# A change to a kernel

A Trainium2 kernel in raw Bass. Each change is traced through the code before it is run; then its result is given, and at the end why.

## The inputs

From the reference program:

~~~python
kernel_name = 'mk_xattn_seq_d1_seqx_r2_4d67ff'
_drawn_inputs = setup_inputs
def setup_inputs(seed: int=0):
    np.random.seed(seed)
    _w = jnp.asarray
    def _rec_inputs():
        import jax
        import jax.numpy as jnp
        _rk = jax.random.key(seed)
        x = -0.0002928 + 1 * jax.random.normal(jax.random.fold_in(_rk, 1), (8, 224, 512), jnp.float32)
        _lenS = 224 - jax.random.randint(jax.random.fold_in(_rk, 7), (8,), 0, max(1, 224 // 4) + 1, jnp.int32)
        _lenS2 = 750 - jax.random.randint(jax.random.fold_in(_rk, 8), (8,), 0, max(1, 750 // 4) + 1, jnp.int32)
        _ctx_1024P = jax.random.normal(jax.random.fold_in(_rk, 11), (8, 16, 512), jnp.float32)
        _ctx_1024c = jax.random.dirichlet(jax.random.fold_in(_rk, 511), 0.3 * jnp.ones((16,), jnp.float32), (8, 750))
        _ctx_1024t = jnp.einsum('bsk,bkd->bsd', _ctx_1024c, _ctx_1024P)
        _ctx_1024t = _ctx_1024t * jax.lax.rsqrt(jnp.mean(jnp.square(_ctx_1024t)) + 1e-12) * 0.953939
        ctx_1024 = -1.39393e-06 + 0.999914 * (_ctx_1024t + 0.3 * jax.random.normal(jax.random.fold_in(_rk, 611), (8, 750, 512), jnp.float32))
        return (x, ctx_1024)
    x, ctx_1024 = _rec_inputs()
    def _L0_xattn_setup():
        import jax, jax.numpy as jnp
        import numpy as np
        D_MODEL = 512
        HEADS = 16
        D_K = D_MODEL // HEADS
        key = jax.random.key(seed)
        ks = jax.random.split(key, 12)
        B, S = (2, 1024)
        s = 1.0 / np.sqrt(D_MODEL)
        return {'queries': jax.random.normal(ks[0], (B, S, D_MODEL), jnp.float32), 'keys': jax.random.normal(ks[1], (B, S, D_MODEL), jnp.float32), 'values': jax.random.normal(ks[2], (B, S, D_MODEL), jnp.float32), 'Wq': jax.random.normal(ks[3], (D_MODEL, D_MODEL), jnp.float32) * s, 'bq': jnp.zeros((D_MODEL,), jnp.float32), 'Wk': jax.random.normal(ks[4], (D_MODEL, D_MODEL), jnp.float32) * s, 'bk': jnp.zeros((D_MODEL,), jnp.float32), 'Wv': jax.random.normal(ks[5], (D_MODEL, D_MODEL), jnp.float32) * s, 'bv': jnp.zeros((D_MODEL,), jnp.float32), 'Wo': jax.random.normal(ks[6], (D_MODEL, D_MODEL), jnp.float32) * s, 'bo': jnp.zeros((D_MODEL,), jnp.float32), 'gamma': jnp.ones((D_MODEL,), jnp.float32), 'beta': jnp.zeros((D_MODEL,), jnp.float32)}
    _L0_xattn_all = _L0_xattn_setup()
    _L0_xattn_in = {k: v for k, v in _L0_xattn_all.items() if k in ('Wq', 'bq', 'Wk', 'bk', 'Wv', 'bv', 'Wo', 'bo', 'gamma', 'beta')}
    del _L0_xattn_all
    return {'x': x, 'ctx_1024': ctx_1024, 'L0_xattn_Wq': _L0_xattn_in['Wq'], 'L0_xattn_bq': _L0_xattn_in['bq'], 'L0_xattn_Wk': _L0_xattn_in['Wk'], 'L0_xattn_bk': _L0_xattn_in['bk'], 'L0_xattn_Wv': _L0_xattn_in['Wv'], 'L0_xattn_bv': _L0_xattn_in['bv'], 'L0_xattn_Wo': _L0_xattn_in['Wo'], 'L0_xattn_bo': _L0_xattn_in['bo'], 'L0_xattn_gamma': _L0_xattn_in['gamma'], 'L0_xattn_beta': _L0_xattn_in['beta']}
def setup_inputs(seed=0):
    import zlib
    import numpy as np
    out = dict(_drawn_inputs(seed))
    spreads = {'L0_xattn_bq': (0.0, 0.422),
     'L0_xattn_bk': (0.0, 0.8),
     'L0_xattn_bv': (0.0, 0.1),
     'L0_xattn_bo': (0.0, 0.1),
     'L0_xattn_gamma': (1.0, 0.2),
     'L0_xattn_beta': (0.0, 0.1)}
    factors = {}
    for name, (base, spread) in spreads.items():
        noise = np.random.default_rng([zlib.crc32(name.encode()), seed]).standard_normal(out[name].shape)
        drawn = base * np.exp(spread * noise) if base else spread * noise
        out[name] = jnp.asarray(drawn.astype(out[name].dtype))
    for name, factor in factors.items():
        out[name] = (out[name] * factor).astype(out[name].dtype)
    return out
~~~

## The kernel

This version passes the check below. Parts that the changes do not touch are left out, as marked.

~~~python
from contextlib import ExitStack
import concourse.bass as bass
from concourse import mybir
F32 = mybir.dt.float32
F16 = mybir.dt.float16
ALU = mybir.AluOpType
ACT = mybir.ActivationFunctionType
AX = mybir.AxisListType
WSCALE = 16.0
DMA = 16
def build(nc, x, ctx_tokens, Wq, bq, Wk, bk, Wv, bv, Wo, bo, gamma, beta, out):
    B, NQ, D = x.shape
    NK = ctx_tokens.shape[1]
    HEADS = 16
    DK = D // HEADS
    P = 128
    DT = D // P
    QP = NQ // 2
    KT = 6
    KP = NK // KT
    KH = NK // 2
    HG = P // DK
    UNITS = HEADS // HG
    UNIT = 2 * HG
    STEPS = UNIT * UNITS
    LAST = B - 1
    SCORE_SCALE = 1.0 / (WSCALE * WSCALE * float(DK) ** 0.5)
    SPLIT_ROWS = ((0, 0), (1, 0), (0, 1))
# ... lines 29 to 68 stand in the diff
        known = isinstance(b, int)
        found = dict(OWN) if not known or b < B else {}
        found.update(NEXT if not known or b < LAST else {})
        found.update(OUTPUT if not known or b > 0 else {})
        return found
    def is_last(u):
        return isinstance(u, int) and u == NU - 1
    def vector_sums(n):
        return isinstance(n, int) and n in VECTOR_HEADS
    def sums_on_gpsimd(n):
        return n - sum(i < n for i in VECTOR_HEADS) if isinstance(n, int) else n
    def has_next(b):
        return NEXT.items() <= tasks_of(b).items()
    def has_output(b):
        return OUTPUT.items() <= tasks_of(b).items()
    def iteration_tasks(b):
        found, splits = {}, 0
        for place, (s, t) in enumerate(sorted(tasks_of(b).items())):
            found[s] = (t, place, splits)
            splits += t[0] in SPLIT_KINDS
        return found
    def tasks_before(b):
        if isinstance(b, int):
            return PRO + sum(len(tasks_of(i)) for i in range(b))
        return PRO - len(OUTPUT) + (len(OWN) + len(NEXT) + len(OUTPUT)) * b
# ... lines 94 to 104 stand in the diff
        def psum(name, shape):
# ... lines 106 to 116 stand in the diff
        ctx_in = sb("ctx_in", [P, KT, D])
        x_in = sb("x_in", [P, 2, D])
        ctxT = sb("ctxT", [P, 2, DT, NK], F16)
        xT = sb("xT", [P, 2, DT, NQ], F16)
        KQ = NK + NQ
        Kc, Qc = slice(0, NK), slice(NK, KQ)
        parts = sb("parts", [P, UNITS, 2, KQ], F16)
        stacks = sb("stacks", [STACK_ROWS + HG, UNITS, HG, KQ], F16)
        v = [sb(f"v{p}", [P, KT, D]) for p in range(2)]
# ... lines 126 to 132 stand in the diff
        ones = sb("ones", [P, DK])
        recip = sb("recip", [P, NQ])
        attn_sums = sb("attn_sums", [P, 2, NQ])
        attn = sb("attn", [P, NQ])
# ... lines 137 to 142 left out
        rstd = sb("rstd", [P, 2])
        eps = sb("eps", [P, 1])
        minus_half = sb("minus_half", [P, 1])
        bias_rows = y[0:3 * DT, 0, 0:P]
# ... lines 147 to 153 stand in the diff
        stacked = [[sem(f"stacked{g}_{h}") for h in range(HG)] for g in range(UNITS)]
        stored = sem("stored")
        scores_ready, maxima_turned, scoresT_ready = sem("scores_ready"), sem("maxima_turned"), sem("scoresT_ready")
# ... lines 157 to 163 stand in the diff
        stats_ready, mean_ready, centered, bias_ready = sem("stats_ready"), sem("mean_ready"), sem("centered"), sem("bias_ready")
        ones_ready, ident_zero, ident_ready = sem("ones_ready"), sem("ident_zero"), sem("ident_ready")
        pick_zero, pick_ready = sem("pick_zero"), sem("pick_ready")
        pair_sums_ready, two_sums_ready, head_sums_ready = sem("pair_sums_ready"), sem("two_sums_ready"), sem("head_sums_ready")
        const_ready, resid_ready, var_eps_ready, rstd_ready = sem("const_ready"), sem("resid_ready"), sem("var_eps_ready"), sem("rstd_ready")
        y_scaled, y_ready = sem("y_scaled"), sem("y_ready")
        def need(eng, s, value):
            if not isinstance(value, int) or value > 0:
                eng.wait_ge(s, value)
# ... lines 173 to 181 left out
        def unit_before(b, g, back):
            u = UNITS * b + g - back
            return u if not isinstance(u, int) or 0 <= u < NU else None
        def due(stage, b, s):
            if isinstance(b, int) and b == B:
                return [(u, u % UNITS) for u in TAIL if TAIL[u].get(stage) == s]
            back, at = STAGES[stage]
            u = unit_before(b, s // UNIT, back)
            return [(u, (s // UNIT - back) % UNITS)] if s % UNIT == at and u is not None else []
        def head_and_tiles(u, piece):
            if is_last(u):
                return piece % HG, piece // HG
# ... lines 194 to 199 stand in the diff
        def split_views(t, bank, part):
            kind = t[0]
            if kind == "ctxT":
                i = t[1]
# ... lines 204 to 209 left out
            g = t[1]
            if kind == "K":
                return parts[:, g, part, KH * t[2]:KH * t[2] + KH], bank[:, 0:KH], bias16["k"][:, g:g + 1]
            return parts[:, g, 1 - part, Qc], bank[:, 0:NQ], bias16["q"][:, g:g + 1]
# ... lines 214 to 223 stand in the diff
                sp.dma_start(resid[0:QP], dram(x, b).rearrange("(q p) d -> p q d", p=QP)).then_inc(resid_loaded, DMA)
            def fill_stack(g):
                for h in range(HG):
                    rows_of_h = slice(DK * h, DK * h + DK)
                    for r, (q_part, k_part) in enumerate(SPLIT_ROWS):
                        to = slice(DK * r, DK * r + DK)
                        if q_part != k_part:
                            sp.dma_start(stacks[to, g, h, :], parts[rows_of_h, g, k_part, :]).then_inc(stacked[g][h], DMA)
                        else:
                            sp.dma_start(stacks[to, g, h, Kc], parts[rows_of_h, g, k_part, Kc]).then_inc(stacked[g][h], DMA)
                            sp.dma_start(stacks[to, g, h, Qc], parts[rows_of_h, g, 1 - q_part, Qc]).then_inc(stacked[g][h], DMA)
            def store(b, q):
                sp.dma_start(dram(out, b).rearrange("(q p) d -> p q d", p=QP)[:, q], y[0:QP, q]).then_inc(stored, DMA)
# ... lines 237 to 248 stand in the diff
            load_w("v", Wv)
# ... lines 250 to 257 stand in the diff
            fill_stack(1)
            load_resid(0)
            def iteration(b, parity):
                tasks = iteration_tasks(b)
# ... lines 262 to 294 stand in the diff
        def _(pe):
            def project_output(q, bank, tiles, batch):
                for k in tiles:
                    if k == 0:
                        pe.wait_ge(attn_low_saved, UNITS * batch + UNITS - 1)
                    if k == UNITS - 1:
                        pe.wait_ge(attn_low_saved, UNITS * batch + UNITS)
                    for a, c in ((0, 0), (0, 1), (1, 0)):
                        last = nc.tensor.matmul(bank[0:QP, :], attn_parts[:, a, k, QP * q:QP * q + QP], wT["o"][:, c, k, :],
                                                start=(k == 0 and (a, c) == (0, 0)), stop=(k == UNITS - 1 and (a, c) == (1, 0)))
                return last
# ... lines 306 to 315 stand in the diff
                    pe.wait_ge(x_loaded, DMA * (batch + 1))
                    for k in range(DT):
                        last = nc.tensor.transpose(bank[:, QP * k:QP * k + QP], x_in[0:QP, t[1], P * k:P * k + P], ident[0:QP, 0:QP])
                elif kind == "W":
                    pe.wait_ge(w_loaded[t[1]], DMA)
                    for f in range(DT):
                        last = nc.tensor.transpose(bank[:, P * f:P * f + P], w_in[:, "qkvo".index(t[1]), f, P * t[2]:P * t[2] + P], ident[:])
                elif kind == "O":
                    last = project_output(t[1], bank, range(UNITS), batch)
                else:
                    first, n_mm = True, 3 * DT
                    for k in range(DT):
                        for a, c in ((0, 0), (0, 1), (1, 0)):
                            if kind == "K":
                                g, half = t[1], t[2]
                                dst, lhsT, rhs = bank[:, 0:KH], wT["k"][:, a, k, P * g:P * g + P], ctxT[:, c, k, KH * half:KH * half + KH]
                            elif kind == "Q":
                                g = t[1]
                                dst, lhsT, rhs = bank[:, 0:NQ], wT["q"][:, a, k, P * g:P * g + P], xT[:, c, k, :]
                            else:
                                i = t[1]
                                dst, lhsT, rhs = bank[0:KP, :], ctxT[:, a, k, KP * i:KP * i + KP], wT["v"][:, c, k, :]
                            n_mm -= 1
                            last = nc.tensor.matmul(dst, lhsT, rhs, start=first, stop=(n_mm == 0))
                            first = False
                last.then_inc(task_ready, 1)
            def scores(s, batch):
# ... lines 343 to 357 stand in the diff
                                               ident[0:QP, 0:QP])
                last.then_inc(maxima_turned, 1)
            def scores_keymajor(u, g, piece):
                h, j = head_and_tiles(u, piece)
# ... lines 362 to 367 left out
                for i in range(2):
                    k = 2 * j + i
                    last = nc.tensor.matmul(ps_scoresT[0:KP, piece % 2, NQ * i:NQ * i + NQ],
                                            stacks[:, g, h, KP * k:KP * k + KP], stacks[:, g, h, Qc],
                                            start=True, stop=True)
                last.then_inc(scoresT_ready, 1)
# ... lines 374 to 381 stand in the diff
                    c = DK * h
                    last = nc.tensor.matmul(ps_attn[c:c + DK, 0:NQ], v[of_batch][0:KP, k, P * g + c:P * g + c + DK],
                                            probsT[0:KP, g % 2, h, k, :], start=(k == 0), stop=(k == KT - 1),
                                            tile_position=(0, c))
                last.then_inc(attn_ready, 1)
# ... lines 387 to 400 stand in the diff
                if isinstance(u, int):
                    need(pe, last_sums_ready, sum(n < HG * (u + 1) for n in VECTOR_HEADS))
                for h in range(HG):
                    c = DK * h
                    last = nc.tensor.matmul(ps_attn[c:c + DK, SUMS:SUMS + NQ], ones[0:KP, :], head_sums[0:KP, g % 2, h, :],
                                            start=True, stop=True, tile_position=(0, c))
# ... lines 407 to 424 stand in the diff
            def iteration(b, parity):
                tasks = iteration_tasks(b)
                before = tasks_before(b)
                for s in range(STEPS):
                    g = s // UNIT
                    if has_step(b, s + 1):
                        scores((s + 1) % STEPS, b if s < STEPS - 1 else b + 1)
                    u = unit_before(b, g, 1)
                    if u is not None:
                        if s % UNIT == 0:
# ... lines 435 to 440 stand in the diff
                    for u, g_u in due("sum_keys", b, s):
                        sum_keys(u, g_u)
                    if isinstance(b, int) and b == B:
                        for k in range(KT):
                            if s == 4 + k:
# ... lines 446 to 460 stand in the diff
            def high_part(t, n, bank):
                if t[0] not in SPLIT_KINDS:
                    return
                act.wait_ge(task_ready, n + 1)
                dst, src, b16 = split_views(t, bank, 0)
                if b16 is not None:
                    nc.scalar.activation(dst, src, ACT.Identity, bias=b16).then_inc(high_saved, 1)
                else:
                    nc.scalar.activation(dst, src, ACT.Copy, scale=WSCALE if t[0] == "W" else 1.0).then_inc(high_saved, 1)
            def save_maxima(u, g):
                act.wait_ge(maxima_turned, u + 1)
                nc.scalar.activation(stacks[STACK_ROWS:STACK_ROWS + HG, g, :, Qc],
                                     ps_scoresT[0:HG, 0:1, 0:NQ].broadcast_to([HG, HG, NQ]),
                                     ACT.Copy, scale=1.0 / MAX_SCALE).then_inc(maxima_saved, 1)
            def exp(u, g, piece):
# ... lines 476 to 479 left out
                    need(act, pair_sums_ready, HG * (u - 1))
                nc.scalar.activation(probsT[0:KP, g % 2, h, 2 * j:2 * j + 2, :].rearrange("p k q -> p (k q)"),
                                     ps_scoresT[0:KP, piece % 2, 0:2 * NQ], ACT.Exp, scale=SCORE_SCALE).then_inc(probs_ready, 1)
# ... lines 483 to 489 stand in the diff
                if task_n is not None:
                    act.wait_ge(task_ready, task_n)
                nc.scalar.activation(attn_parts[:, 0, g, :], attn[:], ACT.Identity,
                                     bias=bias16["v"][:, g:g + 1]).then_inc(attn_high_saved, 1)
# ... lines 494 to 496 left out
                high_part(t, n, pro_banks[n % PRO_BANKS])
            def iteration(b, parity):
                tasks = iteration_tasks(b)
                before = tasks_before(b)
                for s in range(STEPS):
# ... lines 502 to 508 stand in the diff
                    if u is not None:
                        if s % UNIT == 0:
                            save_maxima(u, (g - 1) % UNITS)
# ... lines 512 to 518 left out
        def _(dve):
            def save_task(t, n, splits, bank, batch, parity):
                kind = t[0]
                if kind in SPLIT_KINDS:
                    dst, src, b16 = split_views(t, bank, 1)
                    high = split_views(t, bank, 0)[0]
                    dve.wait_ge(high_saved, splits + 1)
                    if kind == "W":
                        nc.vector.scalar_tensor_tensor(dst, src, WSCALE, high, ALU.mult, ALU.subtract).then_inc(task_saved, 1)
                    elif b16 is not None:
                        nc.vector.scalar_tensor_tensor(dst, src, b16, high, ALU.add, ALU.subtract).then_inc(task_saved, 1)
                    else:
                        nc.vector.tensor_tensor(dst, src, high, ALU.subtract).then_inc(task_saved, 1)
                elif kind == "V":
                    dve.wait_ge(task_ready, n + 1)
                    nc.vector.tensor_copy(v[parity][0:KP, t[1]], bank[0:KP, :]).then_inc(task_saved, 1)
                else:
                    q = t[1]
                    dve.wait_ge(task_ready, n + 1)
                    if q == 0:
                        dve.wait_ge(resid_ready, 2 * (batch + 1))
                    nc.vector.scalar_tensor_tensor(y[0:QP, q], bank[0:QP, :], 1.0 / (WSCALE * WSCALE), resid[0:QP, q],
                                                   ALU.mult, ALU.add).then_inc(task_saved, 1)
                    dve.wait_ge(task_saved, n + 1)
                    nc.vector.bn_stats(stats[0:QP, q], y[0:QP, q]).then_inc(stats_ready, 1)
            def mean_of(q):
                nc.vector.bn_aggr(mean_var[0:QP, q], stats[0:QP, q]).then_inc(mean_ready, 1)
            def center(q, batch):
                dve.wait_ge(rstd_ready, 2 * batch + q + 1)
                nc.vector.tensor_scalar(y[0:QP, q], y[0:QP, q], mean_var[0:QP, q, 0:1], rstd[0:QP, q:q + 1],
                                        ALU.subtract, ALU.mult).then_inc(centered, 1)
            def gamma_beta(q, batch):
                dve.wait_ge(centered, 2 * batch + q + 1)
# ... lines 552 to 567 stand in the diff
                dve.wait_ge(attn_copied, u + 1)
                nc.vector.reciprocal(recip[:, cols], attn_sums[:, 1, cols]).then_inc(recip_ready, 1)
            def scale_attn(u):
# ... lines 571 to 574 left out
            def sum_head(u, g, h):
                dve.wait_ge(probs_ready, PIECES * u + 3 * h + 3)
                nc.vector.tensor_reduce(head_sums[0:KP, g % 2, h, :], probsT[0:KP, g % 2, h].rearrange("p k q -> p q k"),
                                        AX.X, ALU.add).then_inc(last_sums_ready, 1)
# ... lines 579 to 582 left out
            nc.vector.memset(top[:], 0.0).then_inc(top_zero, 1)
            splits = 0
            for n, t in enumerate(prologue):
# ... lines 586 to 598 stand in the diff
                for s in range(STEPS):
                    T = STEPS * b + s
                    g = s // UNIT
# ... lines 602 to 615 stand in the diff
                            sum_head(u, (g - back) % UNITS, h)
                    for half in range(2):
                        for u, _ in due(("invert", half), b, s):
# ... lines 619 to 623 left out
                    last = isinstance(b, int) and b == B
                    wait_for_rstd = 4 if last else 3
# ... lines 626 to 632 left out
        def _(pool):
# ... lines 634 to 643 left out
            for g in range(UNITS):
                k_rows = stacks[STACK_ROWS:STACK_ROWS + HG, g, :, Kc]
                last = nc.gpsimd.affine_select(out=k_rows, in_=k_rows, compare_op=ALU.not_equal, fill=-MAX_SCALE,
# ... lines 647 to 714 left out
~~~

## The check

Each version is built for the chip and then run in the instruction-level simulator with its race detector on. The run must end, and the outputs must be finite and agree with the reference within bounds. A version can fail by a data race, a semaphore race, a deadlock, NaN or inf, wrong values, a read of memory that it has not written, or a refusal by the build. The simulator fills memory that was never written with NaN and refuses most reads of bytes that still belong to an earlier tile.

## Change 1, to the kernel above

~~~diff
--- before.py
+++ after.py
@@ -29,40 +29,40 @@
     STACK_ROWS = DK * len(SPLIT_ROWS)
     STACK_DMAS = 4
     CTX_PARTS = (slice(0, 112), slice(112, KP))
-    HALVES = 2 * STEPS
-    RING = 3
-    BANK = [i % RING for i in range(HALVES)]
-    BANK[-1] = 1
+    BANK_COLS = 512
+    RING = 2
     PIECES = 3 * HG
     WARM_UP = 8
     MAX_SCALE = 1024.0
     NU = B * UNITS
     VECTOR_HEADS = (HG * (NU - 1) - 2, HG * (NU - 1) - 1)
     assert QP * 2 == NQ and KP * KT == NK and UNITS % 2 == 0 and STACK_ROWS + HG <= P and KT == 6
-    OWN = {0: ("K", 2, 0), 1: ("V", 0), 2: ("K", 2, 1), 3: ("Q", 2), 4: ("K", 3, 0), 5: ("V", 1), 8: ("K", 3, 1),
-           9: ("V", 2), 11: ("V", 3), 12: ("Q", 3), 14: ("V", 4), 17: ("V", 5)}
-    NEXT = {6: ("ctxT", 0), 10: ("ctxT", 1), 13: ("ctxT", 2), 15: ("K", 0, 0), 16: ("K", 1, 0), 18: ("ctxT", 3),
-            19: ("ctxT", 4), 20: ("xT", 0), 21: ("ctxT", 5), 22: ("xT", 1), 23: ("K", 0, 1), 25: ("Q", 0),
-            27: ("K", 1, 1), 29: ("Q", 1)}
-    OUTPUT = {24: ("O", 0), 26: ("O", 1)}
-    assert all(len(t) % 2 == 0 for t in (OWN, NEXT, OUTPUT))
+    VISIT = 1
+    OWN = {0: ("K", 2, 1), 3: ("K", 3, 1), 4: ("Q", 2), 5: ("V", 3), 7: ("V", 4), 8: ("Q", 3), 11: ("V", 5)}
+    NEXT = {2: ("ctxT", 0), 6: ("ctxT", 1), 10: ("ctxT", 2), 12: ("xT", 0), 13: ("K", 0, 0), 14: ("ctxT", 3), 15: ("V", 0),
+            16: ("ctxT", 4), 19: ("K", 1, 0), 20: ("ctxT", 5), 22: ("V", 1), 23: ("xT", 1), 24: ("K", 0, 1), 26: ("Q", 0),
+            27: ("V", 2), 28: ("Q", 1), 29: ("K", 1, 1), 30: ("K", 2, 0), 31: ("K", 3, 0)}
+    OUTPUT = {18: ("O", 0), 21: ("O", 1)}
+    TASK_BANKS = 2
+    VISIT_BANK = VISIT % TASK_BANKS
+    EARLY_V = [t[1] for t in NEXT.values() if t[0] == "V"]
+    assert OWN.keys() | NEXT.keys() | OUTPUT.keys() == {s for s in range(STEPS) if s % UNIT != VISIT} and UNIT % TASK_BANKS == 0
     assert not OWN.keys() & NEXT.keys() and not (OWN.keys() | NEXT.keys()) & OUTPUT.keys()
     O_STEPS = sorted(OUTPUT)
-    STAGES = {**{("attend", k): (2, 2 + k) for k in range(KT)}, "sum_keys": (2, 7), "copy": (3, 0), ("invert", 0): (3, 1),
-              ("invert", 1): (3, 2), "scale": (3, 3), "high": (3, 4), "low": (3, 5)}
-    TAIL = {NU - 3: {"copy": 0, ("invert", 0): 1, ("invert", 1): 2, "scale": 3, "high": 4, "low": 5},
-            NU - 2: {**{("attend", k): max(k, 1) for k in range(KT)}, "sum_keys": 5, "copy": 6, ("invert", 0): 7, ("invert", 1): 8,
+    STAGES = {**{("attend", k): (2, VISIT) for k in range(KT)}, "sum_keys": (2, VISIT), "copy": (2, 2), ("invert", 0): (2, 3),
+              ("invert", 1): (2, 4), "scale": (2, 5), "high": (2, 6), "low": (2, 7)}
+    TAIL = {NU - 2: {**{("attend", k): max(k, 1) for k in range(KT)}, "sum_keys": 5, "copy": 6, ("invert", 0): 7, ("invert", 1): 8,
                      "scale": 9, "high": 10, "low": 10},
             NU - 1: {"copy": 11, ("invert", 0): 12, ("invert", 1): 13, "scale": 14, "high": 15, "low": 16}}
     HIGH_STEP, LOW_STEP = STAGES["high"][1], STAGES["low"][1]
     SUM_STEPS = ((1, 4, 0), (1, 5, 1), (1, 7, 2), (2, 0, 3))
-    assert 2 * UNIT + LOW_STEP < O_STEPS[0] and O_STEPS[1] < 3 * UNIT + HIGH_STEP
+    assert UNIT + LOW_STEP < O_STEPS[0] and O_STEPS[1] < 2 * UNIT + HIGH_STEP
     STEP_OF = {t: s for s, t in {**OWN, **NEXT, **OUTPUT}.items()}
     SPLIT_KINDS = ("ctxT", "xT", "K", "Q", "W")
     prologue = ([("xT", 0), ("xT", 1)] + [("ctxT", i) for i in range(3)] + [("W", "k", k) for k in range(DT)]
                 + [("ctxT", i) for i in range(3, KT)] + [("K", 0, 0), ("W", "q", 0), ("W", "q", 1), ("K", 0, 1),
                    ("W", "q", 2), ("W", "q", 3), ("K", 1, 0), ("Q", 0), ("W", "v", 0), ("W", "v", 1), ("W", "v", 2), ("W", "v", 3),
-                   ("K", 1, 1), ("W", "o", 0), ("W", "o", 1), ("W", "o", 2), ("W", "o", 3), ("Q", 1)])
+                   ("K", 1, 1), ("W", "o", 0), ("W", "o", 1), ("W", "o", 2), ("W", "o", 3), ("Q", 1), ("K", 2, 0), ("V", 0), ("K", 3, 0), ("V", 1), ("V", 2)])
     PRO = len(prologue)
     PRO_BIASES = prologue.index(("K", 0, 0))
     def tasks_of(b):
@@ -94,11 +94,18 @@
     def splits_before(b):
         return len([t for t in prologue if t[0] in SPLIT_KINDS]) + len([t for t in {**OWN, **NEXT}.values() if t[0] in SPLIT_KINDS]) * b
     def inputs_of(t):
-        if t not in NEXT.values() or t[0] not in "KQ":
+        if t not in NEXT.values() or t[0] not in "KQV":
             return []
+        if t[0] == "V":
+            return [("ctxT", t[1])]
         return [("xT", 0), ("xT", 1)] if t[0] == "Q" else [("ctxT", i) for i in range(3 * t[2], 3 * t[2] + 3)]
     def batch_of(t, s, b):
         return b - 1 if s in OUTPUT else b + 1 if s in NEXT else b
+    def saved_by(b, step):
+        found = sorted(tasks_of(b))
+        if step < 0:
+            return -1 if step == -2 and not (isinstance(b, int) and b == 0) else 0
+        return sum(s <= step for s in found)
     with ExitStack() as stack:
         def sb(name, shape, dt=F32):
             return stack.enter_context(nc.sbuf_tensor(name, shape, dt))
@@ -106,11 +113,12 @@
             return stack.enter_context(nc.psum_tensor(name, shape, F32))
         def sem(name):
             return stack.enter_context(nc.semaphore(name))
-        ps_scores = psum("ps_scores", [P, RING, 512])
+        ps_scores = psum("ps_scores", [P, RING, 2 * BANK_COLS])
         ps_scoresT = psum("ps_scoresT", [P, 2, 512])
-        ps_attn = psum("ps_attn", [P, 512])
-        ps_task = psum("ps_task", [P, 2, 512])
-        pro_banks = [ps_scores[:, i] for i in range(RING)] + [ps_task[:, i] for i in range(2)]
+        ps_task = psum("ps_task", [P, TASK_BANKS, BANK_COLS])
+        ps_attn = ps_task[:, VISIT_BANK]
+        score_banks = [ps_scores[:, i, c:c + BANK_COLS] for i in range(RING) for c in (0, BANK_COLS)]
+        pro_banks = score_banks + [ps_task[:, i] for i in range(TASK_BANKS)]
         PRO_BANKS = len(pro_banks)
         SUMS = 256
         wT = {w: sb(f"w{w}T", [P, 2, DT, D], F16) for w in "qkvo"}
@@ -126,7 +134,6 @@
         probsT = sb("probsT", [P, 2, HG, KT, NQ])
         w_in = probsT[:].rearrange("p u h k q -> p (u h k q)")[:, 0:4 * DT * D].rearrange(
             "p (w t d) -> p w t d", w=4, t=DT)
-        top_halves = sb("top_halves", [P, 2, 2, HG, 2])
         top = sb("top", [P, 2, HG + P])
         pair_sums = sb("pair_sums", [P, 3, NQ])
         head_sums = sb("head_sums", [P, 2, HG, NQ])
@@ -147,7 +154,7 @@
         bias16 = {w: sb(f"b{w}16", [P, DT]) for w in "qkv"}
         rows = {n: sb(f"{n}_row", [P, D]) for n in ("gamma", "beta", "bo")}
         ident = sb("ident", [P, P])
-        ctx_half_loaded, ctx_loaded, x_loaded = sem("ctx_half_loaded"), sem("ctx_loaded"), sem("x_loaded")
+        ctx_loaded, x_loaded = [sem(f"ctx_loaded{i}") for i in range(2)], sem("x_loaded")
         w_loaded = {w: sem(f"w{w}_loaded") for w in "qkvo"}
         bias_loaded, rows_loaded, bias_turned = sem("bias_loaded"), sem("rows_loaded"), sem("bias_turned")
         resid_loaded = sem("resid_loaded")
@@ -157,7 +164,7 @@
         task_ready, attn_ready, sums_ready = sem("task_ready"), sem("attn_ready"), sem("sums_ready")
         maxima_saved, probs_ready, attn_copied = sem("maxima_saved"), sem("probs_ready"), sem("attn_copied")
         high_saved, attn_high_saved = sem("high_saved"), sem("attn_high_saved")
-        half_top_ready, top_ready, task_saved = sem("half_top_ready"), sem("top_ready"), sem("task_saved")
+        top_ready, task_saved = sem("top_ready"), sem("task_saved")
         top_zero = sem("top_zero")
         recip_ready, attn_scaled, attn_low_saved = sem("recip_ready"), sem("attn_scaled"), sem("attn_low_saved")
         last_sums_ready, last_scaled, last_ready = sem("last_sums_ready"), sem("last_scaled"), sem("last_ready")
@@ -194,6 +201,16 @@
             return piece // 3, piece % 3
         def has_step(b, s):
             return not isinstance(b, int) or 0 <= STEPS * b + s < STEPS * B
+        def task_bank(b, s):
+            return ps_task[:, O_STEPS.index(s) if isinstance(b, int) and b == B else s % TASK_BANKS]
+        def visit_before(b, s):
+            if isinstance(b, int) and b == B:
+                return NU - 2
+            at = s - TASK_BANKS
+            tasks = tasks_of(b)
+            while at >= 0 and at not in tasks and at % UNIT != VISIT:
+                at -= TASK_BANKS
+            return unit_before(b, at // UNIT, 2) if at >= 0 and at % UNIT == VISIT else None
         def pieces_of(s):
             i = s % UNIT
             return (2 * i - 4, 2 * i - 3) if i >= 2 else ()
@@ -214,10 +231,11 @@
         block = stack.enter_context(nc.Block())
         @block.sync
         def _(sp):
-            def load_ctx(b):
+            def load_ctx(b, half):
                 tokens = dram(ctx_tokens, b).rearrange("(k p) d -> p k d", p=KP)
+                tiles = slice(KT // 2 * half, KT // 2 * half + KT // 2)
                 for part in CTX_PARTS:
-                    sp.dma_start(ctx_in[part], tokens[part]).then_inc(ctx_loaded, DMA)
+                    sp.dma_start(ctx_in[part, tiles], tokens[part, tiles]).then_inc(ctx_loaded[half], DMA)
             def load_x(b):
                 sp.dma_start(x_in[0:QP], dram(x, b).rearrange("(q p) d -> p q d", p=QP)).then_inc(x_loaded, DMA)
             def load_resid(b):
@@ -237,12 +255,9 @@
             def load_w(w, W):
                 sp.dma_start(w_in[:, "qkvo".index(w)], W.rearrange("(t p) d -> p t d", p=P)).then_inc(w_loaded[w], DMA)
             load_x(0)
-            first = ctx_tokens[0].rearrange("(k p) d -> p k d", p=KP)
-            for part in CTX_PARTS:
-                sp.dma_start(ctx_in[part, 0:KT // 2], first[part, 0:KT // 2]).then_inc(ctx_half_loaded, DMA)
+            load_ctx(0, 0)
             load_w("k", Wk)
-            for part in CTX_PARTS:
-                sp.dma_start(ctx_in[part, KT // 2:KT], first[part, KT // 2:KT]).then_inc(ctx_loaded, DMA)
+            load_ctx(0, 1)
             for i, v in enumerate((bk, bq, bv)):
                 sp.dma_start(bias_rows[DT * i:DT * i + DT], v.rearrange("(t p) -> t p", p=P)).then_inc(bias_loaded, DMA)
             load_w("q", Wq)
@@ -250,8 +265,9 @@
             load_w("o", Wo)
             sp.wait_ge(task_saved, prologue.index(("Q", 0)) + 1)
             fill_stack(0)
+            for half in range(2):
+                load_ctx(1, half)
             load_x(1)
-            load_ctx(1)
             for name, v in (("gamma", gamma), ("beta", beta), ("bo", bo)):
                 sp.dma_start(rows[name][0:QP], v.partition_broadcast(QP)).then_inc(rows_loaded, DMA)
             sp.wait_ge(task_saved, prologue.index(("Q", 1)) + 1)
@@ -262,33 +278,38 @@
                 before = tasks_before(b)
                 def after(*kinds):
                     return before + max(tasks[STEP_OF[t]][1] for t in kinds) + 1
+                def load_ctx_half(half):
+                    sp.wait_ge(task_ready, after(*[("ctxT", KT // 2 * half + i) for i in range(KT // 2)]))
+                    load_ctx(b + 2, half)
+                def store_half(q):
+                    if q == 1 and isinstance(b, int) and b == B:
+                        sp.wait_ge(last_ready, 1)
+                    else:
+                        sp.wait_ge(y_ready, 2 * (b - 1) + q + 1)
+                    store(b - 1, q)
+                more_loads = has_next(b) and not (isinstance(b, int) and b == LAST - 1)
                 if 0 in tasks:
-                    def fill(g):
-                        sp.wait_ge(task_saved, after(("K", g, 0), ("K", g, 1), ("Q", g)))
+                    for g in (2, 3):
+                        sp.wait_ge(task_saved, after(("K", g, 1), ("Q", g)))
                         fill_stack(g)
-                    fill(2)
-                    fill(3)
+                if more_loads:
+                    for half in range(2):
+                        load_ctx_half(half)
+                    sp.wait_ge(task_ready, after(("xT", 0), ("xT", 1)))
+                    load_x(b + 2)
+                if has_output(b):
+                    store_half(0)
                 if has_next(b):
-                    if not (isinstance(b, int) and b == LAST - 1):
-                        sp.wait_ge(task_ready, after(*[("ctxT", i) for i in range(KT)]))
-                        load_ctx(b + 2)
-                        sp.wait_ge(task_ready, after(("xT", 0), ("xT", 1)))
-                        load_x(b + 2)
                     sp.wait_ge(task_saved, after(("K", 0, 0), ("K", 0, 1), ("Q", 0)))
                     fill_stack(0)
                 if has_output(b):
-                    for q in range(2):
-                        if q == 1 and isinstance(b, int) and b == B:
-                            sp.wait_ge(last_ready, 1)
-                        else:
-                            sp.wait_ge(y_ready, 2 * (b - 1) + q + 1)
-                        store(b - 1, q)
-                    if has_step(b, 0):
-                        sp.wait_ge(stored, 2 * DMA * b)
-                        load_resid(b)
+                    store_half(1)
                 if has_next(b):
                     sp.wait_ge(task_saved, after(("K", 1, 0), ("K", 1, 1), ("Q", 1)))
                     fill_stack(1)
+                if has_output(b) and has_step(b, 0):
+                    sp.wait_ge(stored, 2 * DMA * b)
+                    load_resid(b)
             batches(sp, iteration)
             sp.wait_ge(stored, DMA * 2 * B)
         @block.tensor
@@ -306,10 +327,7 @@
             def task(t, n, bank, batch):
                 kind = t[0]
                 if kind == "ctxT":
-                    if isinstance(batch, int) and batch == 0 and t[1] < KT // 2:
-                        pe.wait_ge(ctx_half_loaded, DMA * len(CTX_PARTS))
-                    else:
-                        pe.wait_ge(ctx_loaded, DMA * len(CTX_PARTS) * (batch + 1))
+                    pe.wait_ge(ctx_loaded[t[1] // (KT // 2)], DMA * len(CTX_PARTS) * (batch + 1))
                     for k in range(DT):
                         last = nc.tensor.transpose(bank[:, KP * k:KP * k + KP], ctx_in[0:KP, t[1], P * k:P * k + P], ident[0:KP, 0:KP])
                 elif kind == "xT":
@@ -343,15 +361,13 @@
                 g, h, q = s // UNIT, s % UNIT // 2, s % 2
                 if q == 0:
                     pe.wait_ge(stacked[g][h], DMA * STACK_DMAS * (batch + 1))
-                for c in range(2):
-                    i = 2 * s + c
-                    before = max(j for j in range(-HALVES, i) if BANK[j % HALVES] == BANK[i])
-                    need(pe, half_top_ready, HALVES * batch + before + 1)
-                    nc.tensor.matmul(ps_scores[0:QP, BANK[i], 0:KH],
-                                     stacks[0:STACK_ROWS, g, h, NK + QP * q:NK + QP * q + QP],
-                                     stacks[0:STACK_ROWS, g, h, KH * c:KH * c + KH], start=True, stop=True).then_inc(scores_ready, 1)
+                need(pe, top_ready, STEPS * batch + s - RING + 1)
+                for keys in (slice(0, BANK_COLS), slice(BANK_COLS, NK)):
+                    last = nc.tensor.matmul(ps_scores[0:QP, s % RING, keys], stacks[0:STACK_ROWS, g, h, NK + QP * q:NK + QP * q + QP],
+                                            stacks[0:STACK_ROWS, g, h, keys], start=True, stop=True)
+                last.then_inc(scores_ready, 1)
             def turn_maxima(u, g):
-                pe.wait_ge(top_ready, u + 1)
+                pe.wait_ge(top_ready, UNIT * (u + 1))
                 need(pe, probs_ready, PIECES * u - 1)
                 for q in range(2):
                     last = nc.tensor.transpose(ps_scoresT[:, 0, QP * q:QP * q + QP], top[0:QP, g % 2, HG * q:HG * q + P],
@@ -374,8 +390,7 @@
             def attend(u, g, k, batch, of_batch):
                 if k == 0:
                     pe.wait_ge(probs_ready, PIECES * (u + 1))
-                    need(pe, attn_copied, u)
-                if g == 0:
+                if g == 0 and k not in EARLY_V:
                     place = next(place for t, place, _ in iteration_tasks(batch).values() if t == ("V", k))
                     pe.wait_ge(task_saved, tasks_before(batch) + place + 1)
                 for h in range(HG):
@@ -387,14 +402,14 @@
             def attend_last(k):
                 u, g = NU - 1, UNITS - 1
                 pe.wait_ge(probs_ready, PIECES * u + HG * (k // 2 + 1))
-                for bank, signal in ((1, attn_ready), (2, sums_ready)):
+                for bank, signal in ((0, attn_ready), (1, sums_ready)):
                     for h in range(HG):
                         c = DK * h
-                        last = nc.tensor.matmul(ps_scores[c:c + DK, bank, 0:NQ],
-                                                v[LAST % 2][0:KP, k, P * g + c:P * g + c + DK] if bank == 1 else ones[0:KP, :],
+                        last = nc.tensor.matmul(ps_scores[c:c + DK, 0, BANK_COLS * bank:BANK_COLS * bank + NQ],
+                                                v[LAST % 2][0:KP, k, P * g + c:P * g + c + DK] if bank == 0 else ones[0:KP, :],
                                                 probsT[0:KP, g % 2, h, k, :], start=(k == 0), stop=(k == KT - 1),
                                                 tile_position=(0, c))
-                    if bank == 1 or k == KT - 1:
+                    if bank == 0 or k == KT - 1:
                         last.then_inc(signal, 1)
             def sum_keys(u, g):
                 pe.wait_ge(head_sums_ready, sums_on_gpsimd(HG * (u + 1)))
@@ -407,18 +422,18 @@
                 last.then_inc(sums_ready, 1)
             pe.wait_ge(ident_ready, 1)
             for _ in range(WARM_UP):
-                nc.tensor.matmul(ps_attn[:, 0:P], ident[:], ident[:], start=True, stop=True)
+                nc.tensor.matmul(ps_scoresT[:, 0, 0:P], ident[:], ident[:], start=True, stop=True)
             for n, t in enumerate(prologue):
                 if n >= PRO_BANKS:
                     pe.wait_ge(task_saved, n - PRO_BANKS + 1)
                 if n == PRO_BIASES:
                     pe.wait_ge(bias_loaded, 3 * DMA)
-                    nc.tensor.transpose(ps_attn[:, 0:3 * DT], bias_rows[:], ident[0:3 * DT, 0:3 * DT]).then_inc(bias_turned, 1)
+                    nc.tensor.transpose(ps_scoresT[:, 0, 0:3 * DT], bias_rows[:], ident[0:3 * DT, 0:3 * DT]).then_inc(bias_turned, 1)
                 if t[0] in "KQ":
                     own = [("xT", 1)] if t[0] == "Q" else [("ctxT", 3 * t[2] + 2)]
                     pe.wait_ge(task_saved, max(prologue.index(i) for i in own + [("W", t[0].lower(), DT - 1)]) + 1)
                 task(t, n, pro_banks[n % PRO_BANKS], 0)
-            pe.wait_ge(task_saved, max(n for n in range(PRO) if n % PRO_BANKS < RING) + 1)
+            pe.wait_ge(task_saved, max(n for n in range(PRO) if n % PRO_BANKS < len(score_banks)) + 1)
             pe.wait_ge(pick_ready, 1)
             pe.wait_ge(ones_ready, 1)
             scores(0, 0)
@@ -435,6 +450,8 @@
                             turn_maxima(u, (g - 1) % UNITS)
                         for piece in pieces_of(s):
                             scores_keymajor(u, (g - 1) % UNITS, piece)
+                    if due(("attend", 0), b, s) and not (isinstance(b, int) and b == B):
+                        pe.wait_ge(task_saved, before + saved_by(b, s - TASK_BANKS))
                     for k in range(KT):
                         for u, g_u in due(("attend", k), b, s):
                             attend(u, g_u, k, b if g >= 2 else b - 1, parity if g >= 2 else 1 - parity)
@@ -446,15 +463,19 @@
                                 attend_last(k)
                     if s in tasks:
                         t, place, _ = tasks[s]
-                        pe.wait_ge(task_saved, before + max([place - 1] + [tasks[STEP_OF[i]][1] + 1 for i in inputs_of(t)]))
+                        pe.wait_ge(task_saved, before + max([saved_by(b, s - TASK_BANKS)] + [tasks[STEP_OF[i]][1] + 1 for i in inputs_of(t)]))
+                        visited = visit_before(b, s)
+                        if visited is not None:
+                            pe.wait_ge(attn_copied, visited + 1)
                         if isinstance(b, int) and b == B:
-                            project_output(t[1], ps_task[:, place % 2], [UNITS - 1], b - 1).then_inc(task_ready, 1)
+                            project_output(t[1], task_bank(b, s), [UNITS - 1], b - 1).then_inc(task_ready, 1)
                         else:
-                            task(t, before + place, ps_task[:, place % 2], batch_of(t, s, b))
+                            task(t, before + place, task_bank(b, s), batch_of(t, s, b))
                     if isinstance(b, int) and b == B and s == 2 * UNIT - 1:
                         pe.wait_ge(task_saved, before)
-                        for t, place, _ in tasks.values():
-                            project_output(t[1], ps_task[:, place % 2], range(UNITS - 1), b - 1)
+                        pe.wait_ge(attn_copied, NU - 1)
+                        for at, (t, _, _) in tasks.items():
+                            project_output(t[1], task_bank(b, at), range(UNITS - 1), b - 1)
             batches(pe, iteration)
         @block.scalar
         def _(act):
@@ -483,7 +504,7 @@
             def copy_attn(u):
                 act.wait_ge(sums_ready, u + 1)
                 need(act, attn_scaled, u)
-                source = ps_attn[:].rearrange("p (a q) -> p a q", a=2) if not is_last(u) else ps_scores[:, 1:3]
+                source = (ps_attn if not is_last(u) else ps_scores[:, 0]).rearrange("p (a q) -> p a q", a=2)
                 nc.scalar.copy(attn_sums[:], source[:, :, 0:NQ]).then_inc(attn_copied, 1)
             def attn_high(u, g, task_n):
                 act.wait_ge(attn_scaled, u + 1)
@@ -502,7 +523,7 @@
                     g = s // UNIT
                     if s - 1 in tasks:
                         t, place, _ = tasks[s - 1]
-                        high_part(t, before + place, ps_task[:, place % 2])
+                        high_part(t, before + place, task_bank(b, s - 1))
                     for u, _ in due("copy", b, s):
                         copy_attn(u)
                     u = unit_before(b, g, 1)
@@ -552,16 +573,12 @@
                 nc.vector.tensor_tensor(y[0:QP, q], y[0:QP, q], rows["gamma"][0:QP], ALU.mult).then_inc(last_scaled, 1)
                 dve.wait_ge(last_scaled, 1)
                 nc.vector.tensor_tensor(y[0:QP, q], y[0:QP, q], rows["beta"][0:QP], ALU.add).then_inc(last_ready, 1)
-            def row_max(s, T):
+            def row_max(s, T, unit):
                 g, h, q = s // UNIT, s % UNIT // 2, s % 2
-                for c in range(2):
-                    dve.wait_ge(scores_ready, 2 * T + c + 1)
-                    nc.vector.tensor_reduce(top_halves[0:QP, g % 2, q, h, c:c + 1], ps_scores[0:QP, BANK[2 * s + c], 0:KH],
-                                            AX.X, ALU.max).then_inc(half_top_ready, 1)
-            def unit_top(g, unit):
-                dve.wait_ge(half_top_ready, 2 * UNIT * (unit + 1))
-                need(dve, maxima_turned, unit - 1)
-                nc.vector.tensor_reduce(top[0:QP, g % 2, 0:2 * HG].rearrange("p (q h) -> p q h", q=2), top_halves[0:QP, g % 2],
+                if s % UNIT == 0:
+                    need(dve, maxima_turned, unit - 1)
+                dve.wait_ge(scores_ready, T + 1)
+                nc.vector.tensor_reduce(top[0:QP, g % 2, HG * q + h:HG * q + h + 1], ps_scores[0:QP, s % RING, 0:NK],
                                         AX.X, ALU.max).then_inc(top_ready, 1)
             def invert_sums(u, half):
                 cols = slice(QP * half, QP * half + QP)
@@ -586,13 +603,13 @@
                 if n == PRO_BIASES:
                     dve.wait_ge(bias_turned, 1)
                     for i, w in enumerate("kqv"):
-                        nc.vector.tensor_scalar(bias16[w][:], ps_attn[:, DT * i:DT * i + DT], WSCALE, None,
+                        nc.vector.tensor_scalar(bias16[w][:], ps_scoresT[:, 0, DT * i:DT * i + DT], WSCALE, None,
                                                 ALU.mult).then_inc(bias_ready, 1)
                     dve.wait_ge(bias_ready, 3)
                 save_task(t, n, splits, pro_banks[n % PRO_BANKS], 0, 0)
                 splits += t[0] in SPLIT_KINDS
             dve.wait_ge(top_zero, 1)
-            row_max(0, 0)
+            row_max(0, 0, 0)
             def iteration(b, parity):
                 tasks = iteration_tasks(b)
                 before = tasks_before(b)
@@ -602,14 +619,13 @@
                     if has_output(b) and s - 2 in O_STEPS:
                         dve.wait_ge(stats_ready, 2 * (b - 1) + O_STEPS.index(s - 2) + 1)
                     if has_step(b, s + 1):
-                        row_max((s + 1) % STEPS, T + 1)
+                        row_max((s + 1) % STEPS, T + 1, UNITS * b + (s + 1) // UNIT)
                     if has_output(b) and s - 2 in O_STEPS:
                         mean_of(O_STEPS.index(s - 2))
-                    if s % UNIT == UNIT - 1 and has_step(b, s):
-                        unit_top(g, UNITS * b + g)
                     if s - 1 in tasks:
                         t, place, splits = tasks[s - 1]
-                        save_task(t, before + place, splits_before(b) + splits, ps_task[:, place % 2], batch_of(t, s - 1, b), parity)
+                        save_task(t, before + place, splits_before(b) + splits, task_bank(b, s - 1), batch_of(t, s - 1, b),
+                                  1 - parity if s - 1 in NEXT else parity)
                     for back, i, h in SUM_STEPS:
                         u = unit_before(b, g, back)
                         if u is not None and s % UNIT == i and vector_sums(HG * u + h):
~~~

### Trace

1. Hunks in order.
- Constants: `RING = 2`, `BANK_COLS = 512`, new `OWN`/`NEXT`/`OUTPUT` step tables, `VISIT = 1`, new `STAGES`/`TAIL`, five more prologue tasks.
- Helpers: `inputs_of` takes V; `saved_by`, `task_bank` and `visit_before` are new.
- PSUM: `ps_scores` [P,2,1024], `ps_attn` aliased to `ps_task[:, 1]`, six prologue banks.
- `top_halves`, `half_top_ready` and `ctx_half_loaded` go; `ctx_loaded` becomes a pair.
- SP: context loaded by halves, stores and fills reordered.
- PE: one score group per step over two banks, `attn_copied` wait moved, last-unit attention in `ps_scores[:, 0]`, warm-up and bias in `ps_scoresT`.
- ACT: `copy_attn` source, `task_bank`.
- DVE: single `row_max`, `task_bank`, parity for early V.

2. PSUM space. `ps_scores` takes 2 x 1024 x 4 = 8 KiB, `ps_scoresT` 4 KiB and `ps_task` 4 KiB. The total is 16 KiB, all eight banks. The score matmuls cover columns 0:512 and 512:750, one bank each, which fits the one-bank rule of the Trainium skill's PSUM page.

3. Score ring. Is score s-2 read before score s overwrites it? `need(pe, top_ready, STEPS * batch + s - RING + 1)` asks for s-1 row maxima, so row s-2 is done. For s = 0 and 1 the values are -1 and 0 and no wait is made. The prologue wait covers n = 33, the last n with n % 6 < 4, so the score banks are drained first.

4. Prologue. Counting gives `PRO` = 35: Wv at 20..23, Q1 at 29, K20 at 30, V0 at 31, K30 at 32, V1 at 33, V2 at 34. V has no explicit input wait, but `pe.wait_ge(task_saved, n - PRO_BANKS + 1)` at n = 31 is 26, beyond Wv's 24. Bias columns in `ps_scoresT` are read by DVE before it saves task 12, and PE needs task_saved 34 before the loop.

5. `ctxT` is single-buffered; its index 2 is the high/low part. Are old tiles overwritten early? Tiles 0..5 are replaced at steps 2, 6, 10, 14, 16, 20. Old tiles 3..5 are read at steps 0, 3, 5, 7, 11, always before their replacement. Old tiles 0..2 had their last readers in the previous iteration. New readers go through `inputs_of`. xT is replaced at 12 and 23, after Q2 (4) and Q3 (8). Both hold.

6. `parts` and `stacks`. K20 for the next batch is written at step 30, after PE has waited on `stacked[2][h]` for every h (score step 22). K30 at 31 follows score step 30, issued at 29. `fill_stack(3)` waits for Q3 at step 8, past the keymajor reads at steps 2..7. No overlap here.

7. Early V. V0..V2 go to `v[1 - parity]` from step 15; the last reader of that buffer in the same iteration is the visit at step 9. PE order plus `task_ready` separates them.

8. Shared bank 1. `attend` lost `need(pe, attn_copied, u)`. Can a visit overwrite an uncopied one? Step 3 after visit 1 gives `visit_before` at = 1 and waits `attn_copied`; 11, 19 and 27 do likewise. In batch 7 step 21 walks 19 to 17 and catches that visit too. Unit 30 in the tail has no such task before it. Its `probs_ready` wait includes exponentials issued on ACT after `act.wait_ge(attn_scaled, u + 1)` for unit 29, which itself follows the copy. This access is ordered.

9. Last unit. `attend_last` writes `ps_scores[:, 0]` at columns 0 and 512; `turn_maxima(31)` has waited top_ready 256 first. `copy_attn` views 2 x 512 and takes 0:224 of each. The shapes agree.

10. Context loads. Each half's semaphore is waited at 32 x (batch+1), and the next load of that half follows `task_ready` of all its three tiles, which needed the previous count. No mixed increments appear.

11. Who saves a task at each step? PE runs task s at step s. ACT's printed line is `if s - 1 in tasks:` inside `for s in range(STEPS)`, and DVE's is the same. With s = 0..31, s-1 runs -1..30. The old table's last task was at 29. The new table has `31: ("K", 3, 0)`, and the assert forces a task at 31. `iteration_tasks` keys are exactly `sorted(tasks_of(b))`, so no key -1 exists at the next iteration's s = 0. Thus K30 at step 31 is issued, but no printed line saves it.

12. Could unseen lines save it? Five lines remain unprinted before each engine's `batches` call and the next block's decorator; on ACT they must issue the exponentials and `attn_high`, on DVE the centring. They are unchanged from a version with no task past 29. Nothing printed shows a flush.

13. Numbers at the edge of batch 0. Batch 0 has 26 tasks, n = 35..60. K30 is n = 60. DVE saves through n = 59, leaving `task_saved` at 60. Splits: 32 in the prologue plus 20 per batch, so `splits_before(1)` = 52, while ACT has made 51.

14. Batch 1. `before` = 61. PE step 0 waits `before - 1` = 60 and passes, issuing K21 as n = 61. ACT at s = 1 does its high part: `high_saved` = 52. DVE at s = 1 waits `high_saved` >= 52 + 0 + 1 = 53 and stops.

15. PE step 1 has unit 2 due. `pe.wait_ge(task_saved, before + saved_by(b, s - TASK_BANKS))` is 61 + saved_by(1,-1) = 61. `task_saved` is 60 and its next increment is the blocked DVE save. ACT's next split is step 2's, needing a `task_ready` that PE cannot issue. PE waits for DVE, DVE for ACT, ACT for PE. The cycle is closed, on every schedule.

16. SP, for completeness. Its new order puts `store_half(0)` before `fill_stack(0)`; output tasks at 18 and 21 precede the next group 0 scores issued at 31. Pool's residual wait is not printed.

17. Weighing. Buffers, banks and ordering closed in every printed place. The step 31 task without a high part or save is certain on the printed lines and met at the second batch's first visit. A hang is forecast; the remaining doubt is the unprinted loop tails.

Verdict before the run: it deadlocks (chance of passing: 13 in 100).

### Result

The version deadlocked.

~~~text
DeadlockException: Deadlock detected!
simulate(): machine quiescent with 6 timeline(s) still parked — deadlock:
  Core 0: DVE waits for ACT, ACT waits for PE, PE waits for DVE.
  The program has branches, so an instruction said to be still to come may never run.
  Core 0: DVE is stuck at I-7282 (TensorScalarPtr, kernel.py:550): high_saved (Sem137) is 52 and must be >= 53. ACT I-5836 (Activation, kernel.py:488) adds 1 on each pass of its loop, and ACT is stuck in that loop at I-5841; 79 more instructions would add to it.
  Core 0: ACT is stuck at I-5841 (RegisterAlu, just before kernel.py:508): sums_ready (Sem133) is 2 and must be >= 3. PE I-1648 (Matmult, kernel.py:420) would add 1, but comes 29 instructions after I-1617, where PE is stuck; 21 more instructions would add to it.
  Core 0: PE is stuck at I-1617 (EventSemaphore, just before kernel.py:398): task_saved (Sem140) is 60 and must be >= 61. DVE I-7282 (TensorScalarPtr, kernel.py:550) would add 1, but DVE is stuck at it; 118 more instructions would add to it.
  Core 0: PL is stuck at I-8597 (RegisterAlu, just before kernel.py:670): probs_ready (Sem135) is 36 and must be >= 39. ACT I-5855 (Activation, kernel.py:502) would add 1, but comes 5 instructions after I-5841, where ACT is stuck; 251 more instructions would add to it.
  Core 0: SP is stuck at I-197 (DMACopy, kernel.py:251): task_saved (Sem140) is 60 and must be >= 65. DVE I-7282 (TensorScalarPtr, kernel.py:550) would add 1, but DVE is stuck at it; 118 more instructions would add to it.
~~~

## Trying a fix

Steps 11 to 15 found it: DVE's `high_saved` 52 against 53 and PE's `task_saved` 60 against 61 are the missing split and save of `("K", 3, 0)`; ACT's `sums_ready` 2 against 3 is the blocked visit. ACT and DVE need that carried task at the next step 0.

~~~diff
--- before.py
+++ after.py
@@ -525,4 +525,6 @@
                         t, place, _ = tasks[s - 1]
                         high_part(t, before + place, task_bank(b, s - 1))
+                    if s == 0 and has_output(b) and has_next(b - 1):
+                        high_part(NEXT[STEPS - 1], before - 1, task_bank(b, STEPS - 1))
                     for u, _ in due("copy", b, s):
                         copy_attn(u)
@@ -623,4 +625,6 @@
                     if has_output(b) and s - 2 in O_STEPS:
                         mean_of(O_STEPS.index(s - 2))
+                    if s == 0 and has_output(b) and has_next(b - 1):
+                        save_task(NEXT[STEPS - 1], before - 1, splits_before(b) - 1, task_bank(b, STEPS - 1), b, parity)
                     if s - 1 in tasks:
                         t, place, splits = tasks[s - 1]
~~~

In batch 1 the carried task is n = 60 with split index 51, so `high_saved` and `task_saved` reach 52 and 61 before K21 is handled. PE can then make its step 1 visit to bank 1. Batch 0 and the tail are excluded by the two conditions. The save needs only score step 1, which PE issues first. The chief risk is a second fault in left-out lines, likely the `attn_high` wait or Pool's order under the moved stages. Chance of passing: 73 in 100.

The patched version passed the check.

The run confirms the two hunks together, not each alone; no chip ran the patched version. The patch cures the fault: the missing split and save are performed, and it gives up no part of the change. One forecast phrase is false: "needs only score step 1". The carried save also stands behind `dve.wait_ge(high_saved, splits + 1)`, so behind ACT's split. The feared fault in left-out lines did not show.

## Why change 1 failed

The rule comes from the code: DVE's wait counts a split, and PE's and SP's waits count a save, that is never issued; ACT's wait only stands behind PE. Before the change the last task was at step 29, so `if s - 1 in tasks:` reached every task within its own iteration. A chip would hang too (not run); the Trainium skill's hang page lists unsatisfiable semaphore waits as a cause.

The trace in hindsight. The forecast of a deadlock was right. Step 11 decided it, and steps 13 to 15 hold. Step 15 names "a `task_ready` that PE cannot issue" for ACT's next split, which is true; the message shows ACT parked earlier, at unit 2's `sums_ready`.

Step 12's "Five lines remain unprinted before each engine's `batches` call" holds for ACT, whose marker 512 to 518 also covers that call and the next decorator; on DVE it misses a second gap, lines 619 to 623. It rested on those left-out lines; the result settles that none saved the step 31 task. Step 16 left Pool's residual wait open. The deadlock did not settle it; the patched version's pass shows that it did not block there.

To carry over. When a step table gains a task in the last step of an iteration, check that every consumer running one step behind still handles it, after the last step of its own iteration or at the start of the next, and recount the semaphores at the first boundary.
